# A change to a kernel

A Trainium2 kernel in raw Bass. Each change is traced through the code before it is run; then its result is given, and at the end why.

## The inputs

From the reference program:

~~~python
kernel_name = 'mk_perceiver_d2_seqx_r4_086a09'
~~~

The reference program's inputs, by name, type and shape:

~~~text
x: float32 [4, 256, 256]
ctx_1024: float32 [4, 4096, 256]
_lenS2: int32 [4]
L0_xattn_ln_gamma: float32 [256]
L0_xattn_ln_beta: float32 [256]
L0_xattn_w_q: float32 [256, 1024]
L0_xattn_w_kv: float32 [256, 2048]
L0_xattn_w_out: float32 [1024, 256]
L0_xattn_b_out: float32 [256]
L0_xattn_gate: float32 [1]
L0_attn_w_qkv: float32 [256, 768]
L0_attn_b_qkv: float32 [768]
L0_attn_w_out: float32 [256, 256]
L0_attn_b_out: float32 [256]
L0_ffn_w1s: float32 [256, 1024]
L0_ffn_w2s: float32 [256, 1024]
L0_ffn_w3s: float32 [1024, 256]
L0_ffn_W1: float32 [8, 256, 1024]
L0_ffn_W2: float32 [8, 256, 1024]
L0_ffn_W3: float32 [8, 1024, 256]
L0_ffn_Wg: float32 [256, 8]
L1_xattn_Wq: float32 [256, 256]
L1_xattn_Wk: float32 [256, 256]
L1_xattn_Wv: float32 [256, 256]
L1_xattn_Wo: float32 [256, 256]
L1_attn_W_qkv: float32 [256, 768]
L1_attn_W_proj: float32 [256, 256]
L1_attn_b_proj: float32 [256]
L1_attn_lambda_q1: float32 [8]
L1_attn_lambda_k1: float32 [8]
L1_attn_lambda_q2: float32 [8]
L1_attn_lambda_k2: float32 [8]
L1_attn_subln_w: float32 [16]
L1_ffn_gate_w: float32 [32, 256]
L1_ffn_e_bias: float32 [32]
L1_ffn_up_w: float32 [32, 128, 256]
L1_ffn_down_w: float32 [32, 256, 128]
L1_ffn_shared_up_w: float32 [512, 256]
L1_ffn_shared_down_w: float32 [256, 512]
~~~

## The kernel

This version passes the check below. Parts that the changes do not touch are left out, as marked.

~~~python
from contextlib import ExitStack
import numpy as np
import concourse.bass as bass
from concourse import mybir
F32 = mybir.dt.float32
F32R = mybir.dt.float32r
I32 = mybir.dt.int32
ALU = mybir.AluOpType
ACT = mybir.ActivationFunctionType
AX = mybir.AxisListType
P = 128
B = 4
SQ = 256
SK = 4096
D = 256
KD = D // P
TOK = B * SQ
NT = TOK // P
EPS = 1e-5
class Scope:
    def __init__(self, nc, stack, prefix, start=0):
        self.nc, self.stack, self.prefix, self.start = nc, stack, prefix, start
    def sb(self, name, shape, dt=F32):
        return self.stack.enter_context(self.nc.sbuf_tensor(f"{self.prefix}_{name}", shape, dt))
    def ps(self, name, shape, dt=F32):
        return self.stack.enter_context(self.nc.psum_tensor(f"{self.prefix}_{name}", shape, dt))
    def sem(self, name, ahead=0):
        handle = self.nc.alloc_semaphore(name=f"{self.prefix}_{name}")
# ... lines 29 to 35 stand in the diff
        mv = s.sb("mv", [P, NT, 2])
        inv = s.sb("inv", [P, NT])
# ... lines 38 to 41 left out
        xn = s.sb("xn", [P, NT, D]) if rows is None else rows
# ... lines 43 to 51 left out
        block = stack.enter_context(nc.Block())
        norms = 2 if twice else 1
        if affine is not None:
            @block.sync
# ... lines 56 to 61 stand in the diff
            def step(ins):
                done[0] += 1
                ins.then_inc(vec, 1)
                dve.wait_ge(vec, done[0])
            for n in range(norms):
                src = x if n == 0 else xn
                for t in range(NT):
                    step(dve.bn_stats(stats[:, t, :], src[:, t, :]))
# ... lines 70 to 91 left out
        def _(pe):
            for t in range(NT):
                pe.wait_ge(xn_ready, t + 1)
                if t >= 2:
                    pe.wait_ge(evacuated, t - 1)
                for k in range(KD):
                    ins = pe.transpose(pt[t % 2][:, k * P:(k + 1) * P], xn[:, t, k * P:(k + 1) * P], ident[:, :])
                ins.then_inc(transposed, 1)
        @block.scalar
        def _(act):
            for n in range(norms):
                act.wait_ge(inv_ready, n + 1)
                act.activation(rstd[:, :], inv[:, :], ACT.Sqrt).then_inc(root_ready, 1)
            for t in range(NT):
                act.wait_ge(transposed, t + 1)
                act.activation(xT[:, :, t * P:(t + 1) * P], pt[t % 2][:, 0:D].rearrange("p (k n) -> p k n", k=KD),
                               ACT.Copy).then_inc(evacuated, 1)
def project_queries(nc, name, w, xT, inner, scale, q_high, q_low):
    blocks = inner // P
    halves = TOK // 512
    with nc.cleanup_on_exit(), ExitStack() as stack:
        s = Scope(nc, stack, name)
        wq = s.sb("wq", [P, KD, inner])
        high = [s.sb(f"high{i}", [P, 512], F32R) for i in range(2)]
        low = [s.sb(f"low{i}", [P, 512], F32R) for i in range(2)]
        qs = [s.sb(f"qs{i}", [P, 512]) for i in range(2)]
        pq = [s.ps(f"pq{i}", [P, 512]) for i in range(2)]
        w_in = s.sem("w_in")
# ... lines 120 to 125 left out
        block = stack.enter_context(nc.Block())
        units = [(m, h) for m in range(blocks) for h in range(halves)]
        @block.sync
        def _(sp):
            sp.dma_start(wq[:, :, :], w.rearrange("(k p) n -> p k n", p=P)).then_inc(w_in, 16)
            for n, (m, h) in enumerate(units):
                rows, cols = slice(m * P, (m + 1) * P), slice(h * 512, (h + 1) * 512)
# ... lines 133 to 140 left out
        def _(pe):
            pe.wait_ge(w_in, 16)
            for n, (m, h) in enumerate(units):
                if n >= 2:
                    pe.wait_ge(q_scaled, n - 1)
                for k in range(KD):
                    ins = pe.matmul(pq[n % 2][:, :], wq[:, k, m * P:(m + 1) * P], xT[:, k, h * 512:(h + 1) * 512],
                                    start=(k == 0), stop=(k == KD - 1))
                ins.then_inc(q_done, 1)
# ... lines 150 to 161 left out
        def _(dve):
            for n in range(len(units)):
                dve.wait_ge(high_ready, n + 1)
                if n >= 2:
                    dve.wait_ge(low_out[n % 2], 16 * (n // 2))
                dve.tensor_tensor(low[n % 2][:, :], qs[n % 2][:, :], high[n % 2][:, :].bitcast(F32),
                                  ALU.subtract).then_inc(low_ready, 1)
PAIRS = 8
CH = SK // P
CG = SK // 512
UN = CH // 2
RING = 4
def wide_attention(nc, ctxT, w_kv, q_high, q_low, ctx_split, w_split, o_out, ident, ones):
    DH = 64
    G = B * PAIRS
    QUADS = G // 2
    R = 8
    ST = CH // 2
# ... lines 180 to 183 left out
    with nc.cleanup_on_exit(), ExitStack() as stack:
# ... lines 185 to 189 left out
        w_k = [s.sb(f"w_k{i}", [P, 2, KD, P], F32R) for i in range(2)]
        w_v = s.sb("w_v", [P, 2, KD, 2 * P], F32R)
        keys = [[s.sb(f"keys{i}{h}", [P, SK], F32R) for h in range(2)] for i in range(2)]
        values = s.sb("values", [P, CH, 2 * P])
        probs = s.sb("probs", [P, R, 2 * SQ])
        acc = s.sb("acc", [P, 2 * SQ])
        w_stage = [probs[:, 2 * i:2 * i + 2, :].rearrange("p a (k j n) -> p a k j n", k=KD, j=2).bitcast(F32R) for i in range(2)]
        w_land = [probs[:, 4 + i, :].rearrange("p (k j n) -> p k j n", k=KD, j=2) for i in range(2)]
# ... lines 198 to 209 left out
        ps_m = s.ps("ps_m", [P, 2, 512])
        ps_k = s.ps("ps_k", [P, 512])
        ps_v = s.ps("ps_v", [P, 512])
        ps_o = s.ps("ps_o", [P, 512])
# ... lines 214 to 219 left out
        first_in, first_high, first_ready = s.sem("first_in"), s.sem("first_high"), s.sem("first_ready")
        w_land_in = [s.sem(f"w_land_in{i}") for i in range(2)]
        w_high, w_low = s.sem("w_high"), s.sem("w_low")
# ... lines 223 to 225 left out
        vproj_done, v_ready = s.sem("vproj_done"), s.sem("v_ready")
# ... lines 227 to 231 left out
        block = stack.enter_context(nc.Block())
# ... lines 233 to 266 left out
            def queries(g):
                if g >= 3:
                    sp.wait_ge(s_ready, (g - 2) * CH)
                rows, cols = slice(g % PAIRS * P, (g % PAIRS + 1) * P), slice(g // PAIRS * SQ, (g // PAIRS + 1) * SQ)
                for half in range(2):
                    sp.dma_start(qh[g % 3][half * DH:(half + 1) * DH, :, :].bitcast(F32),
                                 q_high[rows, cols].rearrange("(h d) n -> d h n", h=2)).then_inc(q_in[g % 3], 16)
                sp.dma_start(ql[g % 3][:, :].bitcast(F32), q_low[rows, cols]).then_inc(q_in[g % 3], 16)
# ... lines 275 to 501 left out
            def take_maximum(g):
                act.wait_ge(mT_done, g + 1)
                if g:
                    act.wait_ge(init_done, g * CH)
                act.activation(m_wide[:, :], ps_v[:, :], ACT.Copy).then_inc(wide_ready, 1)
# ... lines 507 to 573 left out
            def take_values(q, hb):
                dve.wait_ge(vproj_done, 2 * CG * q + hb + 1)
                if q:
                    dve.wait_ge(pv_done, (2 * q - 1) * ST + hb + 1)
                dve.tensor_copy(values[:, 2 * hb:2 * hb + 2, :], ps_v[:, :].rearrange("p (c n) -> p c n", c=2)).then_inc(v_ready, 1)
            def take_maximum(g, k, half):
                dve.wait_ge(m_done, (g * CG + k) * 2 + half + 1)
                dve.tensor_reduce(mx[:, half, :, k], ps_m[:, :, :], AX.X, ALU.max).then_inc(m_taken, 1)
# ... lines 582 to 638 left out
        def _(pool):
# ... lines 640 to 657 left out
            def split_weights(n):
                pair = (n + 1) % PAIRS
                from_land, high, low = w_land[n % 2], w_stage[n % 2][:, 0, :, :, :], w_stage[n % 2][:, 1, :, :, :]
# ... lines 661 to 679 left out
def project_out(nc, name, oT, inner, w, x, bias=None, gate=None):
    blocks = inner // P
    in_dram = len(oT.shape) == 2
    with nc.cleanup_on_exit(), ExitStack() as stack:
# ... lines 684 to 691 left out
        w_in = s.sem("w_in")
# ... lines 693 to 698 left out
        block = stack.enter_context(nc.Block())
        @block.sync
        def _(sp):
            sp.dma_start(w_sb[:, :, :], w.rearrange("(m p) n -> p m n", p=P)).then_inc(w_in, 16)
            for m in range(blocks if in_dram else 0):
                sp.dma_start(o_sb[:, m, :].rearrange("p (b n) -> p b n", b=B),
                             oT.rearrange("(b m p) n -> m p b n", b=B, p=P)[m]).then_inc(o_in[m], 16)
            if bias is not None:
                sp.dma_start(bias_sb[:, :], bias.partition_broadcast(P)).then_inc(row_in, 16)
            if gate is not None:
                sp.dma_start(gate_sb[:, :], gate.partition_broadcast(P)).then_inc(row_in, 16)
        @block.tensor
        def _(pe):
            pe.wait_ge(w_in, 16)
# ... lines 713 to 723 left out
            def _(act):
                act.wait_ge(row_in, 32)
                act.activation(tanh_sb[:, :], gate_sb[:, :], ACT.Tanh).then_inc(tanh_ready, 1)
        @block.vector
        def _(dve):
            rows = (bias is not None) + (gate is not None)
            if rows:
                dve.wait_ge(row_in, 16 * rows)
            if gate is not None:
                dve.wait_ge(tanh_ready, 1)
            for t in range(NT):
# ... lines 735 to 741 left out
                dve.wait_ge(step, t + 1)
# ... lines 743 to 749 stand in the diff
    KEYS = 4
    ROWS = KEYS + 3 * DH
    ST = CH // 2
    VW = DH + 1
    H = 2 * PAIRS
# ... lines 755 to 774 stand in the diff
        offsets = s.sb("offsets", [P, CG])
        ends = s.sb("ends", [P, B, CG])
        lens_i, lens_f = s.sb("lens_i", [P, B], I32), s.sb("lens_f", [P, B])
        edge_rows, edge_ends = s.sb("edge_rows", [P, 3]), s.sb("edge_ends", [P, B])
        sel_num, sel_den = s.sb("sel_num", [P, W]), s.sb("sel_den", [P, W])
# ... lines 780 to 786 left out
        ps_m = [s.ps(f"ps_m{i}", [P, 2, 512]) for i in range(2)]
        ps_p = s.ps("ps_p", [P, 512])
# ... lines 789 to 804 stand in the diff
        s_ready, exp_done, pv_done = s.sem("s_ready"), s.sem("exp_done"), s.sem("pv_done")
# ... lines 806 to 809 left out
        block = stack.enter_context(nc.Block())
# ... lines 811 to 819 left out
        def k_block(a):
            return a + FIRST if a + FIRST < N else None
        def v_block(a):
# ... lines 823 to 837 stand in the diff
                i = buffer(n, value)
                if value and n == CG:
                    sp.wait_ge(kp_done, 1 + 2 * FIRST)
                elif value:
                    sp.wait_ge(vp_done, 1 + 2 * (n - 1))
                elif n >= FIRST:
# ... lines 844 to 846 left out
                sp.dma_start(ctx[i][:, :, :, :].rearrange("p a k n -> p (a k n)").bitcast(F32),
                             ctx_split[n * P:(n + 1) * P, :]).then_inc(ctx_in[i], 16)
            def store_keys(n, m):
                b, k = divmod(n, CG)
# ... lines 851 to 867 stand in the diff
                    sp.dma_start(keys[a % 3][r:r + KEYS, cols].bitcast(F32), edges[4 * b:4 * b + 4, cols]
                                 ).then_inc(keys_in[a % 3][half], 16)
                    for t in range(3):
                        rows = (2 * b + t % 2) * D + i * W + h * DH
                        sp.dma_start(keys[a % 3][r + KEYS + t * DH:r + KEYS + (t + 1) * DH, cols].bitcast(F32),
                                     k_rows[rows:rows + DH, cols]).then_inc(keys_in[a % 3][half], 16)
            def load_queries(a):
# ... lines 875 to 877 left out
                for h in range(2):
                    for t, src in enumerate((q_high, q_high, q_low)):
                        r = h * HEAD + KEYS + t * DH
                        sp.dma_start(q[a % 3][r:r + DH, :].bitcast(F32),
                                     src[i * W + h * DH:i * W + (h + 1) * DH, b * SQ:(b + 1) * SQ]).then_inc(q_in[a % 3], 16)
            def store_edges(b):
                sp.wait_ge(edge_ready, 1 + b + 1)
                sp.dma_start(edges[4 * b:4 * b + 4, :], edge_sb.bitcast(F32)).then_inc(edge_stored, 16)
# ... lines 886 to 920 stand in the diff
                    load_queries(a + 2)
                    load_keys(a + 2, 1)
                if k_block(a + 1) is not None:
                    load_ctx(k_block(a + 1), False)
                if v_block(a + 1) is not None:
                    load_ctx(v_block(a + 1), True)
# ... lines 927 to 935 left out
        def _(pe):
            def project_keys(n, m, bank, parts=range(KD)):
                i = buffer(n, False)
                if m == 0 and 0 in parts:
                    pe.wait_ge(ctx_in[i], 1 + 16 * loads[False, n])
# ... lines 941 to 946 left out
            def project_values(n, half, bank):
                i = buffer(n, True)
                if half == 0:
                    pe.wait_ge(ctx_in[i], 1 + 16 * loads[True, n])
                for j in range(2):
                    cols = slice((2 * half + j) * P, (2 * half + j + 1) * P)
                    x = 0
                    for c in range(KD):
                        for of, w in ((0, w_high), (0, w_low), (1, w_high)):
                            ins = pe.matmul(bank[:, j * D:(j + 1) * D], ctx[i][:, of, c, cols], w[:, 1, c, :],
                                            start=(x == 0), stop=(x == 3 * KD - 1))
                            x += 1
# ... lines 959 to 964 stand in the diff
                if u in (0, ST // 2):
                    pe.wait_ge(keys_in[a % 3][2 * u // ST], 1 + 128 * (a // 3 + 1))
                n = a * ST + u
# ... lines 968 to 994 left out
            def weigh(a, u):
                b, i = divmod(a, PAIRS)
                pe.wait_ge(exp_done, 1 + a * CH + 4 * u + 4)
                if u == 0:
                    pe.wait_ge(ov_ready, 1 + a)
                    pe.wait_ge(v_ready, 1 + 2 * CG * (b + 1))
                for c in range(4 * u, 4 * u + 4):
                    for h in range(2):
                        r = W * (2 * (c % 2) + h)
                        ins = pe.matmul(ps_o[r:r + VW, a % 2, :], v_all[b % 2][:, c, 2 * i + h, :],
                                        probs[:, (a * CH + c) % RP, h * SQ:(h + 1) * SQ],
# ... lines 1006 to 1017 stand in the diff
                for m in range(2):
# ... lines 1019 to 1030 stand in the diff
            pe.wait_ge(v_ready, 1 + 2 * CG)
            for a in range(G):
                kb, vb = k_block(a), v_block(a)
                old = v_block(a - 1) if a else None
                for t in range(ST):
                    scores(a, t)
                    if t == ST - 2 and a + 1 < G:
# ... lines 1038 to 1045 left out
                    if t == 0 and old is not None:
                        pe.wait_ge(v_ready, 1 + 2 * old + 1)
                        project_values(old, 1, ps_p)
                    if t == 4 and a:
                        pe.wait_ge(masked, 1 + 2 * min(a + FIRST, N))
                        pe.wait_ge(v_ready, 1 + 2 * min(a + CG, N))
# ... lines 1052 to 1058 left out
                    if t == 14 and vb is not None:
                        pe.wait_ge(o_ready, 1 + a)
                        pe.wait_ge(masked, 1 + 2 * min(a + FIRST + 1, N))
                        project_values(vb, 0, ps_p)
                    if t == ST - 2:
                        for pair, u in units(a, t):
                            maximum(pair, u)
            weigh(G - 1, CG - 1)
            add_up(G - 1)
        @block.scalar
# ... lines 1069 to 1076 stand in the diff
                if b >= 2:
                    act.wait_ge(pv_done, 1 + (b - 1) * PAIRS * CG)
# ... lines 1079 to 1081 left out
                act.activation(v_all[b % 2][:, c:c + 2, :, 0:DH], bank[:, :].rearrange("p (c h d) -> p c h d", c=2, h=H),
                               ACT.Copy).then_inc(v_ready, 1)
            def exponents(a, t, h):
                c = a * CH + 2 * t
                act.wait_ge(s_ready, 1 + c + h + 1)
                if c >= RP:
                    act.wait_ge(pv_done, 1 + (c - RP) // 4 + 1)
                act.activation(probs[:, c % RP:c % RP + 2, h * SQ:(h + 1) * SQ],
                               ps_s[h][:, :].rearrange("p (c n) -> p c n", c=2), ACT.Exp).then_inc(exp_done, 1)
            def take_maximum(a):
                act.wait_ge(mT_done, 1 + a + 1)
                for h in range(2):
                    act.activation(q[a % 3][h * HEAD:h * HEAD + 2, :], ps_m[1][h * HEAD:h * HEAD + 2, 0, 0:SQ],
                                   ACT.Copy).then_inc(q_ready, 1)
            act.wait_ge(ones_ready, 1 + 1)
            for n in range(FIRST):
# ... lines 1098 to 1105 stand in the diff
                    for h in range(2):
                        exponents(a, t, h)
                    if t == 1 and a and v_block(a - 1) is not None:
                        take_values(v_block(a - 1), 1, ps_p)
# ... lines 1110 to 1113 left out
                    if t == ST - 2 and a + 1 < G:
                        take_maximum(a + 1)
                    if t == 15 and vb is not None:
                        take_values(vb, 0, ps_p)
        @block.vector
        def _(dve):
            def split_weights(j):
                dve.tensor_copy(w_high[:, j, :, :], w_land[:, j, :, :]).then_inc(high_split, 1)
# ... lines 1122 to 1130 stand in the diff
                    dve.wait_ge(edge_stored, 1 + 16 * b)
                dve.tensor_scalar(edge_sb, edge_index, edge_ends[0:4, b:b + 1], edge_rows[0:4, 2:3], ALU.is_ge, ALU.mult
                                  ).then_inc(edge_ready, 1)
            def take_maximum(a, u):
                k, half = divmod(u, 2)
                n = a * ST + u
                dve.wait_ge(m_done, 1 + n + 1)
                dve.tensor_reduce(mx[:, half, :, k], ps_m[n % 2][:, :, :], AX.X, ALU.max).then_inc(m_taken, 1)
            def finish_maximum(a):
                dve.wait_ge(m_taken, 1 + (a + 1) * ST)
# ... lines 1141 to 1145 left out
                dve.scalar_tensor_tensor(msplit[:, :, 1], mrow[:, :], -1.0, msplit[:, :, 0].bitcast(F32),
                                         ALU.mult, ALU.subtract).then_inc(msplit_ready, 1)
            def copy_out(a):
                dve.wait_ge(pv_done, 1 + (a + 1) * CG)
                dve.wait_ge(summed, 1 + a)
                dve.tensor_copy(ov[:, :], ps_o[:, a % 2, :]).then_inc(ov_ready, 1)
            def divide(a):
                dve.wait_ge(summed, 1 + a + 1)
                dve.reciprocal(rden[:, :], ps_p[0:W, SQ:2 * SQ]).then_inc(rden_ready, 1)
# ... lines 1155 to 1162 stand in the diff
            dve.tensor_copy(lens_f[:, :], lens_i[:, :]).then_inc(lens_ready, 1)
            dve.wait_ge(lens_ready, 1 + 1)
            for b in range(B):
                dve.tensor_scalar(ends[:, b, :], offsets[:, :], lens_f[:, b:b + 1], None, ALU.add).then_inc(ends_ready, 1)
# ... lines 1167 to 1169 left out
            dve.wait_ge(edge_in, 1 + 16)
            mark_edges(0)
            for n in range(FIRST):
                mask_keys(n, 0, ps_s[0])
# ... lines 1174 to 1183 stand in the diff
                kb = k_block(a)
                for t in range(ST):
                    if t == 2 and a:
                        copy_out(a - 1)
                    if t == 13 and kb is not None:
                        mask_keys(kb, 1, ps_p)
                    for pair, u in units(a, t):
                        take_maximum(pair, u)
# ... lines 1192 to 1195 left out
                    if t == 9 and kb is not None:
                        mask_keys(kb, 0, ps_p)
            copy_out(G - 1)
            divide(G - 1)
        @block.gpsimd
# ... lines 1201 to 1207 stand in the diff
                    pool.wait_ge(s_ready, 1 + (a - 2) * CH)
                    pool.wait_ge(lo_ready, 1 + 2 * min(a - 2 + FIRST, N))
# ... lines 1210 to 1225 stand in the diff
                take_low(n, 1)
            pool.wait_ge(edge_stored, 1 + 16 * B)
# ... lines 1228 to 1235 left out
def transpose_rows(nc, name, rows, rowsT, ident):
    with nc.cleanup_on_exit(), ExitStack() as stack:
# ... lines 1238 to 1240 left out
        block = stack.enter_context(nc.Block())
        @block.tensor
        def _(pe):
            for t in range(NT):
                if t >= 2:
                    pe.wait_ge(evacuated, t - 1)
                for k in range(KD):
                    ins = pe.transpose(pt[t % 2][:, k * P:(k + 1) * P], rows[:, t, k * P:(k + 1) * P], ident[:, :])
                ins.then_inc(transposed, 1)
        @block.scalar
        def _(act):
            for t in range(NT):
                act.wait_ge(transposed, t + 1)
                act.activation(rowsT[:, :, t * P:(t + 1) * P], pt[t % 2][:, 0:D].rearrange("p (k n) -> p k n", k=KD),
                               ACT.Copy).then_inc(evacuated, 1)
def self_attention(nc, name, xT, w, o_rows, ident, consts, bias=None, v_bias=None, v_rows=None, minus_lam=None):
# ... lines 1257 to 1259 left out
    R = 32 if diff else 64
# ... lines 1261 to 1264 left out
    RP, RW = 8, 3
    scale = (8 if diff else 16) ** -0.5
    with nc.cleanup_on_exit(), ExitStack() as stack:
# ... lines 1268 to 1276 left out
        high = s.sb("high", [P, 8, 512], F32R)
        low = s.sb("low", [P, 8, 512], F32R)
# ... lines 1279 to 1285 left out
        probs = [s.sb(f"probs{i}", [P, 2, SQ]) for i in range(RP)]
# ... lines 1287 to 1289 left out
        ps_m = [s.ps(f"ps_m{i}", [P, 2, 512]) for i in range(2)]
        ps_two = [s.ps(f"ps_two{i}", [P, 2, 512]) for i in range(2)]
        ps_s = [ps_two[0][:, i, :] for i in range(2)]
        ps_q, ps_o = ps_two[1][:, 0, :], ps_two[1][:, 1, :]
        turned = ps_q[:, 0:SQ].rearrange("p (a i d) -> p a i d", a=2, i=4)
        w_in, const_in, bias_in = s.sem("w_in"), s.sem("const_in"), s.sem("bias_in")
        fixed, zeroed = s.sem("fixed"), s.sem("zeroed")
        v_done, v_ready, v_stored = s.sem("v_done"), s.sem("v_ready"), s.sem("v_stored")
# ... lines 1298 to 1304 left out
        block = stack.enter_context(nc.Block())
# ... lines 1306 to 1317 left out
        def spread_place(tiles, e):
# ... lines 1319 to 1321 left out
            a, parity, which = spreads[e]
# ... lines 1323 to 1353 left out
        def _(pe):
            def project_values(t):
                if t >= 2:
                    pe.wait_ge(v_ready, t - 1)
                for k in range(KD):
                    ins = pe.matmul((ps_o if t % 2 else ps_q)[:, 0:D], xT[:, k, t * P:(t + 1) * P], w_sb[:, k, 2 * D:3 * D],
                                    start=(k == 0), stop=(k == KD - 1))
                ins.then_inc(v_done, 1)
# ... lines 1362 to 1370 left out
            def spread_four(e):
# ... lines 1372 to 1375 left out
                for part, of in enumerate((high, low)):
# ... lines 1377 to 1380 left out
                    else:
                        a, parity = spreads[e][0:2]
# ... lines 1383 to 1524 left out
            def take_values(t):
                dve.wait_ge(v_done, t + 1)
                bank = (ps_o if t % 2 else ps_q)[:, 0:D]
                if diff:
                    dve.tensor_copy(v_all[:, t // 2, t % 2, :, 0:DV], bank.rearrange("p (h d) -> p h d", d=DV)).then_inc(v_ready, 1)
                else:
                    dve.tensor_tensor(v_row[:, t, :], bank, v_bias_sb[:, :], ALU.add).then_inc(v_ready, 1)
# ... lines 1532 to 1545 left out
            def take_maximum(n, u):
                dve.wait_ge(m_done, 2 * n + u + 1)
                if n >= 2:
                    dve.wait_ge(msplit_ready, n - 1)
                dve.tensor_reduce(mx[n % 2][:, 2 * u:2 * u + 2, :], ps_m[u][:, :, :].rearrange("p x (a n) -> p x a n", a=2), AX.X, ALU.max
                                  ).then_inc(m_taken, 1)
# ... lines 1552 to 1665 left out
        block = stack.enter_context(nc.Block())
        q1, k1, q2, k2 = vectors
        @block.sync
        def _(sp):
            for a, pair in enumerate(((q1, q2), (k1, k2))):
                for m, vec in enumerate(pair):
                    sp.dma_start(v[:, a, m, :], vec.partition_broadcast(P)).then_inc(loaded, 16)
        @block.scalar
        def _(act):
            act.wait_ge(step, 2)
            act.activation(exps[:, :], dots[:, :], ACT.Exp).then_inc(exp_ready, 1)
        @block.vector
        def _(dve):
            dve.wait_ge(loaded, 64)
            dve.tensor_tensor(prod[:, :, :], v[:, 0, :, :], v[:, 1, :, :], ALU.mult).then_inc(step, 1)
            dve.wait_ge(step, 1)
            dve.tensor_reduce(dots[:, :], prod[:, :, :], AX.X, ALU.add).then_inc(step, 1)
            dve.wait_ge(exp_ready, 1)
            dve.tensor_tensor(dots[:, 0:1], exps[:, 1:2], exps[:, 0:1], ALU.subtract).then_inc(step, 1)
            dve.wait_ge(step, 3)
            dve.tensor_scalar(out[:, 0:1], dots[:, 0:1], LAMBDA_INIT, None, ALU.subtract).then_inc(step, 1)
# ... lines 1687 to 1699 left out
        w_in, limited, squared, inv_ready, root_ready, step = (
            s.sem(n) for n in ("w_in", "limited", "squared", "inv_ready", "root_ready",
                                                                         "step"))
        block = stack.enter_context(nc.Block())
# ... lines 1704 to 1706 left out
        def _(sp):
            sp.dma_start(w[:, :], weight.partition_broadcast(P)).then_inc(w_in, 16)
        @block.scalar
        def _(act):
            act.wait_ge(limited, 1)
            act.activation(sq[:, :], small[:, :], ACT.Square, scale=DOWN).then_inc(squared, 1)
            act.wait_ge(inv_ready, 1)
            act.activation(root[:, :], inv[:, :], ACT.Sqrt).then_inc(root_ready, 1)
# ... lines 1715 to 1737 left out
def route(nc, name, xT, w_gate, weights, rev_index, bias=None):
# ... lines 1739 to 1755 left out
        w_in, product, sig_ready, step = s.sem("w_in"), s.sem("product"), s.sem("sig_ready"), s.sem("step")
        block = stack.enter_context(nc.Block())
        @block.sync
        def _(sp):
            sp.dma_start(w_sb[:, :, :], w_gate.rearrange("(k p) n -> p k n", p=P)).then_inc(w_in, 16)
            sp.dma_start(rev[:, :], rev_index[0:N].partition_broadcast(P)).then_inc(w_in, 16)
            if bias is not None:
                sp.dma_start(bias_sb[:, :], bias.partition_broadcast(P)).then_inc(w_in, 16)
        loads = 32 if bias is None else 48
        @block.tensor
        def _(pe):
            pe.wait_ge(w_in, loads)
            for t in range(NT):
                for k in range(KD):
                    ins = pe.matmul(ps_l[:, t, :], xT[:, k, t * P:(t + 1) * P], w_sb[:, k, :],
                                    start=(k == 0), stop=(k == KD - 1))
            ins.then_inc(product, 1)
        if bias is not None:
            @block.scalar
            def _(act):
                act.wait_ge(product, 1)
                act.activation(scores[:, :, :], ps_l[:, :, :], ACT.Sigmoid).then_inc(sig_ready, 1)
# ... lines 1778 to 1829 left out
def gated_experts(nc, xT, xn, w_gate, order, below, w1, w2, w3, w12_rows, w3_rows, x_slots, y_slots, x, ident, ones):
# ... lines 1831 to 1835 left out
    HALF = IB // 2
    WIDE = HALF * P
# ... lines 1838 to 1848 left out
        block_of, earlier = order_sb[:, 16:32], order_sb[:, 32:96].rearrange("p (a b) -> p a b", a=NE)
# ... lines 1850 to 1862 left out
        high = [[s.sb(f"high{h}_{j}", [P, KD, WIDE], F32R) for j in range(2)]
                + [s.sb(f"high{h}_2", [P, HALF, D], F32R)] for h in range(2)]
        low = [[s.sb(f"low{h}_{j}", [P, KD, WIDE], F32R) for j in range(2)]
               + [s.sb(f"low{h}_2", [P, HALF, D], F32R)] for h in range(2)]
# ... lines 1867 to 1888 left out
        w_in = [s.sem(f"w_in{i}") for i in range(2)]
        w_high = [s.sem(f"w_high{i}") for i in range(2)]
        w_low = [s.sem(f"w_low{i}") for i in range(2)]
# ... lines 1892 to 1902 left out
        block = stack.enter_context(nc.Block())
# ... lines 1904 to 2209 left out
def squared_experts(nc, xT, up, down, weights, x):
# ... lines 2211 to 2214 left out
    WL, WR, RH = 3, 3, 4
    with nc.cleanup_on_exit(), ExitStack() as stack:
# ... lines 2217 to 2219 left out
        w_high = [s.sb(f"w_high{i}", [P, 2 * D], F32R) for i in range(WR)]
        w_low = [s.sb(f"w_low{i}", [P, 2 * D], F32R) for i in range(WR)]
# ... lines 2222 to 2227 left out
        w_in = [s.sem(f"w_in{i}") for i in range(WL)]
# ... lines 2229 to 2231 left out
        block = stack.enter_context(nc.Block())
        @block.sync
        def _(sp):
            for e in range(E):
                if e >= WL:
                    sp.wait_ge(high_ready, e - WL + 1)
                    sp.wait_ge(low_ready, e - WL + 1)
                sp.dma_start(land[e % WL][:, 0:D].rearrange("p (k n) -> p k n", k=KD), up[e].rearrange("(k p) n -> p k n", p=P)
                             ).then_inc(w_in[e % WL], 16)
                sp.dma_start(land[e % WL][:, D:2 * D], down[e]).then_inc(w_in[e % WL], 16)
        @block.tensor
        def _(pe):
            def first(n):
                e, th = n // TH, n % TH
                cols = slice(th * 512, (th + 1) * 512)
# ... lines 2247 to 2291 left out
        def _(dve):
# ... lines 2293 to 2308 left out
            dve.tensor_tensor(x_low[:, :, :], xT[:, :, :], x_high[:, :, :].bitcast(F32), ALU.subtract).then_inc(x_split, 1)
# ... lines 2310 to 2315 left out
        def _(pool):
            for e in range(E):
                pool.wait_ge(w_in[e % WL], 32 * (e // WL + 1))
                if e >= WR:
                    pool.wait_ge(y_done, TH * (e - WR + 1))
                pool.tensor_copy(w_high[e % WR][:, :], land[e % WL][:, :]).then_inc(high_ready, 1)
                pool.wait_ge(high_ready, e + 1)
                pool.tensor_tensor(w_low[e % WR][:, :], land[e % WL][:, :], w_high[e % WR][:, :].bitcast(F32), ALU.subtract
                                   ).then_inc(low_ready, 1)
def perceiver(nc, a):
    with nc.cleanup_on_exit(), ExitStack() as stack:
        s = Scope(nc, stack, "g")
        x = s.sb("x", [P, NT, D])
        ident = s.sb("ident", [P, P])
# ... lines 2330 to 2334 left out
        q_high1, q_low1, oT1 = scratch("q_high1", D, TOK), scratch("q_low1", D, TOK), scratch("oT1", B * D, SQ)
        v_rows0 = scratch("v_rows0", TOK, D)
        ctx_split = scratch("ctx_split", B * CG * P, 2 * KD * 512)
        w_split = scratch("w_split", PAIRS * P, 4 * KD * P)
        k_rows1, edges1 = scratch("k_rows1", B * 2 * D, SK), scratch("edges1", B * 4, SK)
# ... lines 2340 to 2342 left out
        with nc.Block() as block:
            @block.sync
            def _(sp):
                sp.dma_start(x[:, :, :], x_rows).then_inc(loaded, 16)
# ... lines 2347 to 2356 stand in the diff
                inner = Scope(nc, inner_stack, name)
                xT = inner.sb("xT", [P, KD, TOK])
                o = inner.sb("o", [P, NT, D])
                lam = None
                if lambdas is not None:
                    lam = inner.sb("lam", [P, 1])
                    minus_lambda(nc, lambdas, lam)
                normalize_and_transpose(nc, name + "_norm", x, xT, ident)
# ... lines 2365 to 2375 left out
        with ExitStack() as inner_stack:
            inner = Scope(nc, inner_stack, "f0")
            xT = inner.sb("xT", [P, KD, TOK])
            xn = inner.sb("xn", [P, NT, D])
# ... lines 2380 to 2388 stand in the diff
                    lambdas=tuple(a["L1_attn_lambda_" + n] for n in ("q1", "k1", "q2", "k2")), subln_w=a["L1_attn_subln_w"])
        with ExitStack() as inner_stack:
            inner = Scope(nc, inner_stack, "f1")
            xT = inner.sb("xT", [P, KD, TOK])
            weights = inner.sb("weights", [P, a["up_all"].shape[0], NT])
            normalize_and_transpose(nc, "f1_norm", x, xT, ident)
            route(nc, "f1_route", xT, a["gateT"], weights, a["rev_index1"], a["L1_ffn_e_bias"])
# ... lines 2396 to 2398 left out
            def _(sp):
                sp.dma_start(out_rows, x[:, :, :]).then_inc(stored, 16)
                sp.wait_ge(stored, 16)
def shape_constants():
    f = np.float32
    sel_num = np.zeros((P, 32), f)
    sel_den = np.zeros((P, 32), f)
# ... lines 2406 to 2470 left out
~~~

## The check

Each version is built for the chip and then run in the instruction-level simulator with its race detector on. The run must end, and the outputs must be finite and agree with the reference within bounds. A version can fail by a data race, a semaphore race, a deadlock, NaN or inf, wrong values, a read of memory that it has not written, or a refusal by the build. The simulator fills memory that was never written with NaN and refuses most reads of bytes that still belong to an earlier tile.

## Change 1, to the kernel above

~~~diff
--- before.py
+++ after.py
@@ -29,7 +29,7 @@
         if self.start + ahead:
             self.nc.gpsimd.sem_inc(handle, self.start + ahead)
         return handle
-def normalize_and_transpose(nc, name, x, xT, ident, affine=None, twice=False, rows=None):
+def normalize_and_transpose(nc, name, x, xT, ident, affine=None, twice=False, rows=None, ahead=None):
     with nc.cleanup_on_exit(), ExitStack() as stack:
         s = Scope(nc, stack, name)
         stats = s.sb("stats", [P, NT, 6])
@@ -56,6 +56,17 @@
             def _(sp):
                 sp.dma_start(gb[:, 0, :], affine[0].partition_broadcast(P)).then_inc(affine_in, 16)
                 sp.dma_start(gb[:, 1, :], affine[1].partition_broadcast(P)).then_inc(affine_in, 16)
+        if ahead is not None:
+            ctx, ctx_split, w_land, sources = ahead
+            ahead_in = s.sem("ahead_in")
+            @block.sync
+            def _(sp):
+                for j, src in enumerate(sources):
+                    sp.dma_start(w_land[:, j, :, :], src.rearrange("(k p) n -> p k n", p=P)).then_inc(ahead_in, 16)
+                for n in range(4):
+                    sp.dma_start(ctx[n][:, :, :, :].rearrange("p a k n -> p (a k n)").bitcast(F32),
+                                 ctx_split[n * P:(n + 1) * P, :]).then_inc(ahead_in, 16)
+                sp.wait_ge(ahead_in, 96)
         @block.vector
         def _(dve):
             done = [0]
@@ -743,7 +754,7 @@
                 scale = tanh_sb[:, 0:1] if gate is not None else 1.0
                 dve.scalar_tensor_tensor(x[:, t, :], y[t % 2][:, :], scale, x[:, t, :],
                                          ALU.mult, ALU.add).then_inc(added, 1)
-def narrow_attention(nc, ctx_split, w_k, w_v, lens, q_high, q_low, k_rows, edges, o_out, ident, consts):
+def narrow_attention(nc, ctx_split, ctx, probs, lens, q_high, q_low, k_rows, edges, o_out, ident, consts):
     DH = 16
     W = 2 * DH
     HEAD = 64
@@ -755,20 +766,19 @@
     G = B * PAIRS
     N = B * CG
     RP = 12
-    AHEAD = 3
+    AHEAD = 2
     FIRST = CG + AHEAD
     HK = SK // 2
     with nc.cleanup_on_exit(), ExitStack() as stack:
         s = Scope(nc, stack, "na", 1)
         w_high = s.sb("w_high", [P, 2, KD, D], F32R)
         w_low = s.sb("w_low", [P, 2, KD, D], F32R)
-        ctx = [s.sb(f"ctx{i}", [P, 2, KD, 512], F32R) for i in range(4)]
         k_masked = [s.sb(f"k_masked{m}", [P, 512]) for m in range(2)]
         k_high = [s.sb(f"k_high{m}", [P, 512], F32R) for m in range(2)]
-        k_low = [k_masked[m][:, :].bitcast(F32R) for m in range(2)]
+        first_masked = [probs[:, 2 + m, :] for m in range(2)]
+        first_high = [probs[:, 4 + m, :].bitcast(F32R) for m in range(2)]
         keys = [s.sb(f"keys{i}", [P, SK], F32R) for i in range(3)]
         v_all = [s.sb(f"v_all{i}", [P, CH, H, VW]) for i in range(2)]
-        probs = s.sb("probs", [P, RP, 2 * SQ])
         w_land = probs[:, 0:2, :].rearrange("p c (k n) -> p c k n", k=KD)
         q = [s.sb(f"q{i}", [P, SQ], F32R) for i in range(3)]
         key_index = s.sb("key_index", [P, 512])
@@ -789,16 +799,16 @@
         ps_o = s.ps("ps_o", [P, 2, SQ])
         spare = v_all[1][0:4, :, :, :].rearrange("p c h d -> p (c h d)")
         edge_index, edge_sb = spare[:, 0:SK], spare[:, SK:2 * SK].bitcast(F32R)
-        w_in, const_in, edge_in = s.sem("w_in"), s.sem("const_in"), s.sem("edge_in")
+        const_in, edge_in = s.sem("const_in"), s.sem("edge_in")
         sel_in = s.sem("sel_in")
         high_split, low_split = s.sem("high_split"), s.sem("low_split")
-        fixed, q_fixed, q_zero = s.sem("fixed"), s.sem("q_fixed"), s.sem("q_zero")
+        q_fixed, q_zero = s.sem("q_fixed"), s.sem("q_zero")
         lens_ready, ends_ready = s.sem("lens_ready"), s.sem("ends_ready")
         edge_ready, edge_stored, ones_ready = s.sem("edge_ready"), s.sem("edge_stored"), s.sem("ones_ready")
         ctx_in = [s.sem(f"ctx_in{i}") for i in range(4)]
         kp_done, masked, hi_ready, lo_ready = (s.sem(n) for n in ("kp_done", "masked", "hi_ready", "lo_ready"))
-        hi_stored = [s.sem(f"hi_stored{m}") for m in range(2)]
-        lo_stored = [s.sem(f"lo_stored{m}") for m in range(2)]
+        hi_stored = [[s.sem(f"hi_stored{m}{i}") for i in range(2)] for m in range(2)]
+        lo_stored = [[s.sem(f"lo_stored{m}{i}") for i in range(2)] for m in range(2)]
         vp_done, v_ready = s.sem("vp_done"), s.sem("v_ready")
         keys_in = [[s.sem(f"keys_in{i}{half}") for half in range(2)] for i in range(3)]
         q_in = [s.sem(f"q_in{i}") for i in range(3)]
@@ -823,15 +833,24 @@
             return a + CG if a + CG < N else None
         def buffer(n, value):
             return n % 4 if n < (CG if value else FIRST) else 2 + n % 2 if value else n % 2
-        loads, count = {}, [0] * 4
+        loads, count = {}, [-1] * 4
         for value, first, last in ((False, 0, N), (True, CG, N)):
             for n in range(first, last):
                 count[buffer(n, value)] += 1
                 loads[value, n] = count[buffer(n, value)]
         for n in range(CG):
             loads[True, n] = loads[False, n]
-        def first_bank(n, half):
-            return ps_m[1][:, 0, :] if half == 0 and n < 4 else ps_p
+        first_values = ps_o[:, :, :].rearrange("p a n -> p (a n)")
+        def first_bank(half):
+            return ps_p if half else first_values
+        FIRST_UNITS = {5: (0, 1), 6: (2, 3, 4), 7: (5, 6, 7), 9: (8, 9, 10)}
+        REST_UNITS = range(11, ST)
+        def masked_of(n, m):
+            return first_masked[m] if n < FIRST and n % 2 == 0 else k_masked[m][:, :]
+        def high_of(n, m):
+            return first_high[m] if n < FIRST and n % 2 == 0 else k_high[m][:, :]
+        def reused(n):
+            return n - 2 if 2 <= n < FIRST else n - 1 if n >= FIRST else None
         @block.sync
         def _(sp):
             def load_ctx(n, value):
@@ -851,17 +870,18 @@
                 cols = slice(k * 512, (k + 1) * 512)
                 rows = 2 * b * D + m * P
                 sp.wait_ge(hi_ready, 1 + 2 * n + m + 1)
-                sp.dma_start(k_rows[rows:rows + P, cols], k_high[m][:, :].bitcast(F32)).then_inc(hi_stored[m], 16)
+                sp.dma_start(k_rows[rows:rows + P, cols], high_of(n, m).bitcast(F32)).then_inc(hi_stored[m][n % 2], 16)
                 sp.wait_ge(lo_ready, 1 + 2 * n + m + 1)
-                sp.dma_start(k_rows[rows + D:rows + D + P, cols], k_masked[m][:, :]).then_inc(lo_stored[m], 16)
+                sp.dma_start(k_rows[rows + D:rows + D + P, cols], masked_of(n, m)).then_inc(lo_stored[m][n % 2], 16)
             def load_keys(a, half):
                 b, i = divmod(a, PAIRS)
                 m = i // 4
                 cols = slice(half * HK, (half + 1) * HK)
                 if a >= 3:
                     sp.wait_ge(s_ready, 1 + (a - 2) * CH)
-                sp.wait_ge(hi_stored[m], 1 + 16 * (b * CG + (half + 1) * (CG // 2)))
-                sp.wait_ge(lo_stored[m], 1 + 16 * (b * CG + (half + 1) * (CG // 2)))
+                for parity in range(2):
+                    sp.wait_ge(hi_stored[m][parity], 1 + 16 * (b * CG + (half + 1) * (CG // 2)) // 2)
+                    sp.wait_ge(lo_stored[m][parity], 1 + 16 * (b * CG + (half + 1) * (CG // 2)) // 2)
                 sp.wait_ge(edge_stored, 1 + 16 * (b + 1))
                 for h in range(2):
                     r = h * HEAD
@@ -886,35 +906,35 @@
             def store_out(a):
                 sp.wait_ge(o_ready, 1 + a + 1)
                 sp.dma_start(o_out[a * W:(a + 1) * W, :], o_sb[a % 2][:, :]).then_inc(o_stored[a % 2], 16)
-            for j, src in enumerate((w_k, w_v)):
-                sp.dma_start(w_land[:, j, :, :], src.rearrange("(k p) n -> p k n", p=P)).then_inc(w_in, 16)
-            load_ctx(0, False)
             sp.dma_start(key_index[:, :], consts["key_index"][0:512].partition_broadcast(P)).then_inc(const_in, 16)
             sp.dma_start(offsets[:, :], consts["offsets"].partition_broadcast(P)).then_inc(const_in, 16)
             sp.dma_start(lens_i[:, :], lens.partition_broadcast(P)).then_inc(const_in, 16)
             sp.dma_start(edge_rows[0:4, :], consts["edge_rows"]).then_inc(const_in, 16)
             sp.dma_start(edge_index, consts["key_index"].partition_broadcast(4)).then_inc(edge_in, 16)
-            for n in range(1, 4):
-                load_ctx(n, False)
-            sp.dma_start(sel_num[:, :], consts["sel_num"]).then_inc(sel_in, 16)
-            sp.dma_start(sel_den[:, :], consts["sel_den"]).then_inc(sel_in, 16)
-            sp.wait_ge(q_fixed, 1 + 6)
-            load_queries(0)
-            load_queries(1)
             store_edges(0)
             for n in range(FIRST):
                 store_keys(n, 0)
                 store_keys(n, 1)
                 if n + 4 < FIRST:
                     load_ctx(n + 4, False)
+                if n == 0:
+                    sp.wait_ge(q_fixed, 1 + 6)
+                    load_queries(0)
+                if n == 1:
+                    load_queries(1)
+                    sp.dma_start(sel_num[:, :], consts["sel_num"]).then_inc(sel_in, 16)
+                    sp.dma_start(sel_den[:, :], consts["sel_den"]).then_inc(sel_in, 16)
                 if n in (2, 4, 6):
                     store_edges(n // 2)
-                if n == 3 or n == 7:
-                    load_keys(0, n // 4)
+                if n == 4:
+                    load_keys(0, 0)
+                if n == 6:
+                    load_keys(1, 0)
+                if n == 8:
+                    load_keys(0, 1)
+            load_keys(1, 1)
             load_ctx(FIRST, False)
             load_ctx(CG, True)
-            load_keys(1, 0)
-            load_keys(1, 1)
             for a in range(G):
                 if a + 2 < G:
                     load_keys(a + 2, 0)
@@ -959,6 +979,8 @@
                 ins.then_inc(vp_done, 1)
             def maximum(a, u):
                 k, half = divmod(u, 2)
+                if (a, u) == (0, 0):
+                    pe.wait_ge(q_fixed, 1 + 6)
                 if u == 0:
                     pe.wait_ge(q_in[a % 3], 1 + 96 * (a // 3 + 1))
                     pe.wait_ge(q_zero, 1 + 2 * (a + 1))
@@ -1006,12 +1028,11 @@
                                         start=(c < 2), stop=(c >= CH - 2), tile_position=(0, r))
                 ins.then_inc(pv_done, 1)
             def add_up(a):
+                if a == 0:
+                    pe.wait_ge(sel_in, 1 + 32)
                 pe.wait_ge(ov_ready, 1 + a + 1)
                 pe.matmul(ps_p[0:W, 0:SQ], sel_num[:, :], ov[:, :], start=True, stop=True)
                 pe.matmul(ps_p[0:W, SQ:2 * SQ], sel_den[:, :], ov[:, :], start=True, stop=True).then_inc(summed, 1)
-            pe.wait_ge(sel_in, 1 + 32)
-            pe.wait_ge(fixed, 1 + 1)
-            pe.wait_ge(q_fixed, 1 + 6)
             pe.wait_ge(high_split, 1 + 2)
             pe.wait_ge(low_split, 1 + 2)
             for n in range(FIRST):
@@ -1019,12 +1040,11 @@
                     pe.wait_ge(masked, 1 + max(2 * (n - 1) + m + 1, 0))
                     project_keys(n, m, ps_s[m])
                 for half in range(2 if n < CG else 0):
-                    pe.wait_ge(v_ready, 1 + (2 * n + half if n >= 4 else max(2 * n + half - 1, 0)))
-                    project_values(n, half, first_bank(n, half))
-                if n >= 5:
-                    maximum(0, 2 * (n - 5))
-                    maximum(0, 2 * (n - 5) + 1)
-            for u in range(2 * (FIRST - 5), ST):
+                    pe.wait_ge(v_ready, 1 + max(2 * n + half - 1, 0))
+                    project_values(n, half, first_bank(half))
+                for u in FIRST_UNITS.get(n, ()):
+                    maximum(0, u)
+            for u in REST_UNITS:
                 maximum(0, u)
             turn_maximum(0)
             pe.wait_ge(masked, 1 + 2 * FIRST)
@@ -1069,8 +1089,9 @@
         def _(act):
             def take_high(n, m):
                 act.wait_ge(masked, 1 + 2 * n + m + 1)
-                act.wait_ge(hi_stored[m], 1 + 16 * n)
-                act.activation(k_high[m][:, :], k_masked[m][:, :], ACT.Copy).then_inc(hi_ready, 1)
+                if reused(n) is not None:
+                    act.wait_ge(hi_stored[m][reused(n) % 2], 1 + 16 * (reused(n) // 2 + 1))
+                act.activation(high_of(n, m), masked_of(n, m), ACT.Copy).then_inc(hi_ready, 1)
             def take_values(n, half, bank):
                 b, k = divmod(n, CG)
                 act.wait_ge(vp_done, 1 + 2 * n + half + 1)
@@ -1098,8 +1119,11 @@
                 take_high(n, 0)
                 take_high(n, 1)
                 for half in range(2 if n < CG else 0):
-                    take_values(n, half, first_bank(n, half))
+                    take_values(n, half, first_bank(half))
             take_maximum(0)
+            for m in range(2):
+                act.wait_ge(hi_stored[m][0], 1 + 16 * (FIRST // 2))
+                act.wait_ge(lo_stored[m][0], 1 + 16 * (FIRST // 2))
             for a in range(G):
                 kb, vb = k_block(a), v_block(a)
                 for t in range(ST):
@@ -1122,9 +1146,10 @@
             def mask_keys(n, m, bank):
                 b, k = divmod(n, CG)
                 dve.wait_ge(kp_done, 1 + 2 * n + m + 1)
-                dve.wait_ge(hi_ready, 1 + max(2 * (n - 1) + m + 1, 0))
-                dve.wait_ge(lo_stored[m], 1 + 16 * n)
-                dve.scalar_tensor_tensor(k_masked[m][:, :], key_index[:, :], ends[:, b, k:k + 1], bank[:, :],
+                if reused(n) is not None:
+                    dve.wait_ge(lo_stored[m][reused(n) % 2], 1 + 16 * (reused(n) // 2 + 1))
+                    dve.wait_ge(hi_ready, 1 + 2 * reused(n) + m + 1)
+                dve.scalar_tensor_tensor(masked_of(n, m), key_index[:, :], ends[:, b, k:k + 1], bank[:, :],
                                          ALU.is_lt, ALU.mult).then_inc(masked, 1)
             def mark_edges(b):
                 if b:
@@ -1155,8 +1180,6 @@
                 dve.wait_ge(rden_ready, 1 + a + 1)
                 dve.wait_ge(o_stored[a % 2], 1 + 16 * (a // 2))
                 dve.tensor_tensor(o_sb[a % 2][:, :], ps_p[0:W, 0:SQ], rden[:, :], ALU.mult).then_inc(o_ready, 1)
-            dve.memset(ps_o[:, :, :], 0.0).then_inc(fixed, 1)
-            dve.wait_ge(w_in, 1 + 32)
             for j in range(2):
                 split_weights(j)
             dve.wait_ge(const_in, 1 + 64)
@@ -1174,10 +1197,9 @@
                 mask_keys(n, 1, ps_s[1])
                 if n in (1, 3, 5):
                     mark_edges(n // 2 + 1)
-                if n >= 5:
-                    take_maximum(0, 2 * (n - 5))
-                    take_maximum(0, 2 * (n - 5) + 1)
-            for u in range(2 * (FIRST - 5), ST):
+                for u in FIRST_UNITS.get(n, ()):
+                    take_maximum(0, u)
+            for u in REST_UNITS:
                 take_maximum(0, u)
             finish_maximum(0)
             for a in range(G):
@@ -1201,7 +1223,7 @@
         def _(pool):
             def take_low(n, m):
                 pool.wait_ge(hi_ready, 1 + 2 * n + m + 1)
-                pool.tensor_tensor(k_low[m], k_masked[m][:, :], k_high[m][:, :].bitcast(F32), ALU.subtract
+                pool.tensor_tensor(masked_of(n, m).bitcast(F32R), masked_of(n, m), high_of(n, m).bitcast(F32), ALU.subtract
                                    ).then_inc(lo_ready, 1)
             def clear_shift(a):
                 if a >= 3:
@@ -1210,16 +1232,17 @@
                 for h in range(2):
                     pool.memset(q[a % 3][h * HEAD:h * HEAD + 2, :].bitcast(F32), 0.0).then_inc(q_zero, 1)
                     pool.wait_ge(q_zero, 1 + 2 * a + h + 1)
+            for j in range(2):
+                pool.wait_ge(high_split, 1 + j + 1)
+                pool.tensor_tensor(w_low[:, j, :, :], w_land[:, j, :, :], w_high[:, j, :, :].bitcast(F32), ALU.subtract
+                                   ).then_inc(low_split, 1)
+            pool.wait_ge(low_split, 1 + 2)
             for i in range(3):
                 for h in range(2):
                     pool.memset(q[i][h * HEAD:h * HEAD + KEYS, :].bitcast(F32), 1.0).then_inc(q_fixed, 1)
             pool.wait_ge(q_fixed, 1 + 6)
             for a in range(3):
                 clear_shift(a)
-            for j in range(2):
-                pool.wait_ge(high_split, 1 + j + 1)
-                pool.tensor_tensor(w_low[:, j, :, :], w_land[:, j, :, :], w_high[:, j, :, :].bitcast(F32), ALU.subtract
-                                   ).then_inc(low_split, 1)
             pool.memset(v_all[0][:, :, :, DH:VW], 1.0).then_inc(ones_ready, 1)
             for n in range(FIRST):
                 take_low(n, 0)
@@ -2347,10 +2370,10 @@
                 sp.dma_start(ident[:, :], a["ident"]).then_inc(loaded, 16)
                 sp.dma_start(ones[:, :], a["ones"]).then_inc(loaded, 16)
                 sp.wait_ge(loaded, 48)
-        def queries(name, w, inner, scale, high, low, affine=None):
+        def queries(name, w, inner, scale, high, low, affine=None, ahead=None):
             with ExitStack() as inner_stack:
                 xT = Scope(nc, inner_stack, name).sb("xT", [P, KD, TOK])
-                normalize_and_transpose(nc, name + "_norm", x, xT, ident, affine, affine is not None)
+                normalize_and_transpose(nc, name + "_norm", x, xT, ident, affine, affine is not None, ahead=ahead)
                 project_queries(nc, name + "_proj", w, xT, inner, scale, high, low)
         def attend_self(name, w_qkv, consts, w_out, b_out, bias=None, v_bias=None, v_rows=None, lambdas=None, subln_w=None):
             with ExitStack() as inner_stack:
@@ -2380,9 +2403,13 @@
             normalize_and_transpose(nc, "f0_norm", x, xT, ident, rows=xn)
             gated_experts(nc, xT, xn, a["L0_ffn_Wg"], a["order0"], a["below"], a["L0_ffn_w1s"], a["L0_ffn_w2s"], a["L0_ffn_w3s"],
                           a["w12_rows"], a["w3_rows"], x_slots0, y_slots0, x, ident, ones)
-        queries("x1", a["L1_xattn_Wq"], D, 0.25, q_high1, q_low1)
-        narrow_attention(nc, ctx_split, a["L1_xattn_Wk"], a["L1_xattn_Wv"], a["_lenS2"], q_high1, q_low1, k_rows1, edges1,
-                         oT1, ident, a)
+        with ExitStack() as inner_stack:
+            inner = Scope(nc, inner_stack, "np")
+            ctx = [inner.sb(f"ctx{i}", [P, 2, KD, 512], F32R) for i in range(4)]
+            probs = inner.sb("probs", [P, 12, 2 * SQ])
+            w_land = probs[:, 0:2, :].rearrange("p c (k n) -> p c k n", k=KD)
+            queries("x1", a["L1_xattn_Wq"], D, 0.25, q_high1, q_low1, ahead=(ctx, ctx_split, w_land, (a["L1_xattn_Wk"], a["L1_xattn_Wv"])))
+            narrow_attention(nc, ctx_split, ctx, probs, a["_lenS2"], q_high1, q_low1, k_rows1, edges1, oT1, ident, a)
         project_out(nc, "x1_out", oT1, D, a["L1_xattn_Wo"], x)
         attend_self("s1", a["L1_attn_W_qkv"], {"sel": a["sel1"], "one_rows": a["one_rows1"], "own_rows": a["own_rows1"]},
                     a["L1_attn_W_proj"], a["L1_attn_b_proj"],
~~~

### Trace

1. Hunks in order.
- `normalize_and_transpose`: new `ahead`, semaphore `ahead_in`, six DMAs into `w_land` and `ctx[0..3]`, then a wait for 96.
- `narrow_attention`: `ctx` and `probs` become arguments, AHEAD 3 to 2, `first_masked` at probs rows 2 and 3, `first_high` at rows 4 and 5.
- Semaphores: `w_in` and `fixed` go; `hi_stored` and `lo_stored` split by parity.
- `count` starts at -1; `first_bank` uses ps_o and ps_p; new unit tables and `reused`.
- SP: new store and load order. PE: `sel_in` and `q_fixed` waits move, `fixed` goes, `v_ready` waits change.
- ACT: new store waits before the main loop. DVE: memset of ps_o and wait on `w_in` go.
- Pool: `w_low` comes before the q memsets. Caller: an outer scope `np`.

2. Constants: CG = 8, CH = 32, ST = 16, PAIRS = 8, G = 32, N = 32, FIRST = 10.

3. Are the preloaded bytes there before use? Two weight and four ctx DMAs give 6 * 16 = 96, and `sp.wait_ge(ahead_in, 96)` takes the full count in an earlier block. Affine is None for x1, so that block has one sync program. `w_land` is the same view, `probs[:, 0:2, :]` with k = 2, in both places. DVE and PE then read with no further wait, which is sound as the earlier block has finished.

4. ctx counts. Buffers 0..3 take n = 0..3 with count 0, so PE waits for 1, the starting value. n = 4..7 get count 1; n = 8, 9 get count 2 on buffers 0, 1; n = 10 gets 3 on buffer 0. Value 8 goes to buffer 2 with count 2: its loads there are n = 6 and value 8, 32 increments, wait 33. Value 9 is alike on buffer 3. Value 8 overwrites buffer 2 only after `sp.wait_ge(kp_done, 1 + 2 * FIRST)`, which follows all reads of block 6 in PE order. The waits of key reloads on lines 844 to 846 are left out. Counts agree.

5. Masked and high buffers. Even n below 10 use the probs rows; odd n, and all n from 10, use `k_masked` and `k_high`. `reused(2)` = 0, `reused(9)` = 7, `reused(10)` = 9, `reused(31)` = 30: each is the previous holder. For n = 2, mask waits `lo_stored[m][0]` ≥ 17; for n = 9, `lo_stored[m][1]` ≥ 1 + 16 * 4 = 65 (blocks 1, 3, 5, 7); for n = 10, `[1]` ≥ 81 (block 9 too); for n = 11, `[0]` ≥ 1 + 16 * 6 (0, 2, 4, 6, 8, 10). Right.
Does Pool still read high when ACT overwrites it? `take_high` waits `masked(n)`, which waited for the low store of the old block, which came after Pool's subtraction.

6. Can two DMAs in flight meet one of these waits? The Trainium skill's DMA page warns of two in flight on one semaphore. Store n+2 of the high half follows `take_high(n+2)`, which below FIRST waits for store n and beyond block 10 comes after the wait for it in `take_high(n+1)`; the low half goes through mask. The gap is 8 to 10, where `reused(10)` is 9. ACT's new lines wait `hi_stored[m][0]` and `lo_stored[m][0]` ≥ 1 + 16 * 5 before the main loop, hence before block 10's `hi_ready`. One DMA at a time on each.

7. `load_keys` sums: `1 + 16 * (...) // 2` parses as 1 + (16x) // 2. x = 4 gives 33: blocks 0, 2 on parity 0 and 1, 3 on parity 1. x = 8 gives 65: four each. x = 32 gives 257: sixteen each. Good.

8. Does exponent output overwrite live probs rows? Rows 0..5 are written at t = 0..2. The weights were read by DVE and Pool before `low_split`, which PE awaited before any `s_ready`. Rows 2..5 were last read by the stores of block 8, which ACT awaited. The subtraction is before the low store. Ordered.

9. Removed memset: `copy_out` reads all 128 partitions of `ps_o[:, a % 2, :]`, while `weigh` writes only 17 rows from 0, 32, 64 and 96. Are rows 17..31 unwritten? `first_values` is the whole ps_o bank, 512 columns, and `project_values(n, 0, ...)` writes [P, 256] for j = 0 and 1. All partitions and both halves hold finite values. The other rows meet the selector rows whose contents are partly left out; the memset's zeros came through the same matmul with finite results, and a selector meant to pick 16 rows must be zero elsewhere to avoid row mixing. Finite times zero is zero. The PSUM page's stale-accumulation rule does not bite, since the unwritten rows are no output of `weigh` and each quadrant's first matmul has `start=(c < 2)`.

10. Bank turnover: half 0 of n waits `v_ready` ≥ 1 + 2n - 1, value (n-1, 0) evacuated; half 1 waits 1 + 2n, (n-1, 1) evacuated. First trip waits 1. `weigh` waits `v_ready` 1 + 16, so ACT has left ps_o. ps_m[1] no longer carries values.

11. Unit tables: 0,1 / 2..4 / 5..7 / 8..10 / 11..15 cover 0..15 once, in the same order on PE and DVE. Unit 0 needs keys half 0, unit 8 half 1. SP issues `load_keys(0, 0)` at n = 4, after store 4 and `load_ctx(8)`; PE asks after projecting n = 5. `load_keys(0, 1)` comes at n = 8, before store 9, and needs stores through 7; PE asks at n = 9 after the projections. `mark_edges(3)` at n = 5 needs edge store 2, issued at n = 4. ctx 9 is loaded at SP n = 5, whose store of block 5 depends on projections that PE issued before unit 0. No cycle.

12. Start-up: Pool waits `high_split`, builds `w_low`, fills q, and only then serves lows. SP blocks on `store_edges(0)`, which needs DVE after `const_in` (four DMAs, 64) and `edge_in`, both issued earlier. The queries wait for `q_fixed` at n = 0, behind low stores whose subtractions Pool does after it. `load_queries` writes from row KEYS = 4 on, disjoint from the memset rows. PE's wait for `q_fixed` stands in `maximum(0, 0)`; `sel_in` 33 stands in `add_up(0)`, the printed reader of the selectors.

13. Is AHEAD = 2 enough? SP loads pair a+2 at iteration a before the left-out lines that should store block a+10. At a = 6, pair 8 needs blocks through 15; iteration 5 handled 5 + 10 = 15. At a = 14: 23 needed, 23 handled. At a = 22: 31, 31. Tight, without a wait on its own future. Pool's `clear_shift(3)` asks `lo_ready` through block 10, which is `k_block(0)`.

14. Space: ctx (32 KiB) and probs (24 KiB) only move outward, so narrow attention's sum is unchanged; the query phase adds small buffers. Operands: Pool touches only SBUF, and the bitcasts are 4-byte to 4-byte.

15. Weighing: no fault found. The riskiest accesses are ACT's exponents over rows 2..5, closed by the `FIRST // 2` waits, and `copy_out` over ps_o without the memset, closed by the full-bank value projections. The left-out SP lines keep some doubt. The forecast is a pass.

Verdict before the run: it passes the check (chance of passing: 86 in 100).

### Result

The version passed the check. It also gave the right result on a Trainium2 chip.

## Why change 1 passed

A near version failed with a data race:

~~~text
RaceCondition: Serialization hazard (Pool instruction with Q7 core 4 writing SBUF partitions 64-79 then Pool instruction with Q7 core 0 writing SBUF partitions 64-79): the earlier instruction is Pool instruction #1105 and engine Pool is only synchronized with Pool instructions through #1103 when the current instruction issues; two Q7 cores both reading, or both writing, the same 16 SBUF partitions at the same time can corrupt data and hang the Pool engine (seen on trn2 hardware). Make the Pool engine wait for the earlier instruction's completion before it issues the current one.
Earlier instruction:
[cut]
~~~

From that version to this one:

~~~diff
--- before.py
+++ after.py
@@ -1237,4 +1237,5 @@
                 pool.tensor_tensor(w_low[:, j, :, :], w_land[:, j, :, :], w_high[:, j, :, :].bitcast(F32), ALU.subtract
                                    ).then_inc(low_split, 1)
+            pool.wait_ge(low_split, 1 + 2)
             for i in range(3):
                 for h in range(2):
~~~

The riskiest place is Pool's new order. The `w_low` subtractions now come just before the q memsets. A subtraction starts at partition 0, so Q7 core 4 writes partitions 64-79. `pool.memset(q[i][h * HEAD:h * HEAD + KEYS, :].bitcast(F32), 1.0)` with h = 1 starts at partition 64, so core 0 writes inside that group. The buffers differ; the clash is over the partitions.

The deciding rule is in the message: two Q7 cores must not both write the same 16 partitions at once, and Pool must wait for the earlier instruction. The Trainium skill's GPSIMD page adds that consecutive Pool instructions are no barrier between the cores.

`pool.wait_ge(low_split, 1 + 2)` makes Pool wait for both subtractions. The near version differs only by lacking it, and its message names core 4, then core 0, on 64-79. The pair is likely a `w_low` subtraction (#1105) and the first h = 1 memset, since the message as printed does not show the operands. The wait on `high_split` between subtractions orders Pool after DVE, not after Pool itself.

Before the change, the q memsets came first, and the `q_zero` waits in `clear_shift` stood between them and the subtractions.

The trace in hindsight. The pass was reached without the deciding reason: step 12 says Pool "builds `w_low`, fills q" and checks that order only for a deadlock. It omits the new `low_split` wait and the core map, and step 15 names other accesses as the riskiest. Steps 5 to 8 do close the buffer and semaphore risks; the counts 65, 81 and 97 and the wait values 33, 65 and 257 recompute. Step 9 rested on selector contents left out, and steps 4 and 13 on SP lines left out. The pass and the right result on the chip agree with these guesses in the runs made, without showing the lines.

To carry over. When Pool work is reordered, compare the start partitions of neighbouring Pool instructions: if different Q7 cores would write the same 16 partitions, look for a wait on the earlier one's completion, even when the buffers differ.
